# A change to a kernel

A Trainium2 kernel in raw Bass for eight cores. Each change is traced through the code before it is run; then its result is given, and at the end why.

## The inputs

From the reference program:

~~~python
kernel_name = 'mk_adaln_d1_jaxref_1024_30a9f1'
~~~

The reference program's inputs, by name, type and shape, before any split over the cores:

~~~text
L0_attn_x: float32 [8, 4096, 1024]
L0_attn_ln1_w: float32 [1024]
L0_attn_ln1_b: float32 [1024]
L0_attn_q_w: float32 [1024, 1024]
L0_attn_q_b: float32 [1024]
L0_attn_k_w: float32 [1024, 1024]
L0_attn_k_b: float32 [1024]
L0_attn_v_w: float32 [1024, 1024]
L0_attn_v_b: float32 [1024]
L0_attn_o_w: float32 [1024, 1024]
L0_attn_o_b: float32 [1024]
L0_attn_ln2_w: float32 [1024]
L0_attn_ln2_b: float32 [1024]
L0_attn_fc_w: float32 [4096, 1024]
L0_attn_fc_b: float32 [4096]
L0_attn_proj_w: float32 [1024, 4096]
L0_attn_proj_b: float32 [1024]
L0_ffn_w_gate: float32 [4096, 1024]
L0_ffn_w_up: float32 [4096, 1024]
L0_ffn_w_down: float32 [1024, 4096]
L0_c: float32 [8, 1024]
L0_wmod: float32 [1024, 6144]
~~~

## The kernel

This version passes the check below. Parts that the changes do not touch are left out, as marked.

~~~python
import numpy as np
import ml_dtypes
from contextlib import ExitStack
import concourse.bass as bass
import concourse.mybir as mybir
from concourse.bass_utils import run_bass_kernel_spmd
F32 = mybir.dt.float32
BF16 = mybir.dt.bfloat16
F16 = mybir.dt.float16
FP8 = mybir.dt.float8e4
I32 = mybir.dt.int32
I8 = mybir.dt.int8
# ... lines 13 to 18 left out
KC = D // 128
EPS = 1e-5
TTOT = 4096
CX = 256
def build_nc(ttot=TTOT):
    NX = ttot // CX
    NP = NX
    NT = ttot // 128
    nc = bass.Bass("TRN2", target_bir_lowering=False)
    dr = {}
    def din(name, shape, dt=F32):
        dr[name] = nc.dram_tensor(name, list(shape), dt, kind="ExternalInput").ap()
# ... lines 31 to 43 left out
    out = nc.dram_tensor("out", [ttot, D], F32, kind="ExternalOutput").ap()
    def dscr(name, shape, dt):
        return nc.dram_tensor(name, list(shape), dt, kind="Internal").ap()
# ... lines 47 to 59 left out
    def at(name, kib, shape, dt=F32, extra=0):
        return nc.alloc_sbuf_tensor_at(name, list(shape), dt,
                                       offset=BASE + int(kib * 1024) + extra)
    def sem(name):
        return ctx.enter_context(nc.semaphore(name))
# ... lines 65 to 108 left out
    prep = [at("prep%d" % i, 160 + 2 * i, [128, 512]) for i in range(3)]
# ... lines 110 to 145 left out
    def sm(name, shape, dt=F32):
        n = int(np.prod(shape[1:])) * (4 if dt in (F32, I32) else 2)
        n = (n + 31) // 32 * 32
        t = nc.alloc_sbuf_tensor_at(name, list(shape), dt, offset=BASE + small[0])
# ... lines 150 to 173 left out
    rw = sm("rw", [128, 3])
# ... lines 175 to 186 left out
    TR = P[3][:, :].bitcast(BF16)
    XB = [P[0], P[1], P[2]]
    SA, SB, NUM, DEN = P[4], P[5], P[6], P[7]
# ... lines 190 to 192 left out
    UB = [P[1], P[2]]
# ... lines 194 to 220 left out
    ptr_mm = sem("ptr_mm"); pev_out = sem("pev_out")
    fc_mm = sem("fc_mm"); gelu_out = sem("gelu_out")
    pj_mm = sem("pj_mm"); pj_t = sem("pj_t"); pj_g = sem("pj_g"); pj_out = sem("pj_out")
    xp_in = [sem("xp_in%d" % j) for j in range(2)]
    x1_st = [sem("x1_st%d" % j) for j in range(2)]
# ... lines 226 to 232 stand in the diff
    fb_in = sem("fb_in")
    w_in = [sem("w_in%d" % j) for j in range(4)]
    dq_in = sem("dq_in");
    pt_st = [sem("pt_st%d" % b) for b in range(2)]
    a_in = [sem("a_in%d" % b) for b in range(2)]
# ... lines 238 to 241 left out
    s_s = sem("s_s")
# ... lines 243 to 263 left out
    for c in range(NX):
        for sl, kind in enumerate(slots(c)):
            n = slot_number(c, sl)
            if kind == "kq":
                xadd(("kq", c, n), kq_act, 16 * c + 2 * n + 2)
            elif kind == "v":
# ... lines 270 to 296 left out
    FCORD = list(range(16)) + list(range(24, 32)) + list(range(16, 24))
    PJPART = (0, 2, 3, 1)
    def hbt(c, j):
        return hb[(c % 4) * 2 + j]
    def x2_stored(c, j):
        return x2_st[2 * (c % 2) + j], 16 * (c // 2 + 1)
    bg = [[] for _ in range(NP)]
    stats = [("stat", w, b) for w in range(3) for b in range(64)]
# ... lines 305 to 318 stand in the diff
    def share(steps, chunks, room):
        done = 0
        for k, c in enumerate(chunks):
            upto = len(steps) * sum(room[:k + 1]) // sum(room)
            bg[c].extend(steps[done:upto])
            done = upto
    share(stats, list(range(CS + 1)), [5] + [10] * CS)
    tch = list(range(CS + 1, CT + 1))
    share(tern, tch, [6 if c in MODC else 10 for c in tch])
    bgflat = [st for c in range(NP) for st in bg[c]]
# ... lines 329 to 331 left out
    nterns = {}
    tcount = 0
    for q, st in enumerate(bgflat):
        if st[0] == "tern":
            nterns[q] = tcount
            tcount += 1
    def tern_slot(n):
        return n % 4 if n < NFIRST else n % 8
# ... lines 340 to 347 left out
    for n in range(192):
        w, b = tern[n][1:]
        sl = tern_slot(n)
        free = []
        if sl in last_in:
            w0, b0 = tern[last_in[sl]][1:]
            if w0 or g_group(b0)[1] != 1:
                free.append((w8_st[sl], 16 * stored[sl]))
            if w0 == 0:
                free.append((t_sum, 4 * g_group(b0)[0] + 4))
# ... lines 358 to 365 left out
    for q, st in enumerate(bgflat):
# ... lines 367 to 373 left out
    def bg_src(s):
        kind, w, b = s
        if kind == "mod":
# ... lines 377 to 382 left out
    def bg_parts(c):
        lo, hi = bgbase[c], bgbase[c + 1]
        n = hi - lo
        if c == 0:
            cut = [0, 0, 0]
        elif c in MODC:
            cut = [0, 4, 16]
        else:
            cut = [0, n // 4, n // 2]
        rest = n - cut[2]
        cut += [cut[2] + rest // 4, cut[2] + rest // 2, cut[2] + 3 * rest // 4, n]
        return [range(lo + cut[i], lo + cut[i + 1]) for i in range(6)]
# ... lines 395 to 403 left out
    with nc.Block() as block:
        @block.sync
        def _(s):
# ... lines 407 to 545 left out
            def bg_store(q):
                kind, w, b = bgflat[q]
                if kind == "tern":
                    sl = tern_slot(nterns[q])
# ... lines 550 to 561 left out
            def g_store(q):
                kind, w, b = bgflat[q]
                if kind == "tern" and w == 0 and g_group(b)[1] == 3:
                    m = g_group(b)[0]
                    s.wait_ge(t_sum, 4 * m + 4)
                    for x in range(4):
                        s.dma_start(out=scr_g7[m % 4, :, GT1 + x, m // 4, :], in_=tt[x][:]
                                    ).then_inc(tt_st, 16)
            def bg_loads(qs):
                for q in qs:
                    if q >= 3:
                        s.wait_ge(prep_used, q - 2)
                    s.dma_start(out=prep[q % 3][:], in_=bg_src(bgflat[q])
                                ).then_inc(prep_in[q % 3], 16)
# ... lines 576 to 579 left out
            def x1_load(i):
                s.wait_ge(x1_st[i % 2], 16 * (i // 2 + 1))
                if i < 4:
                    last = (2 * NP - 2) % 4
                    s.wait_ge(pj_out, 4 * NP if i in (last, last + 1) else 4 * (NP - 1))
                else:
                    s.wait_ge(f_xq, i - 3)
                s.dma_start(out=x1r[i % 4][:], in_=scr_x1[128 * i:128 * (i + 1), :]
                            ).then_inc(x2_in[i % 4], 16)
# ... lines 589 to 595 left out
            def a_load(i, x):
                tile = 2 * i + x // 2
                s.wait_ge(pt_st[x % 2], 16 * (tile + 1))
                if i == 0:
                    s.wait_ge(f_u, 8 * NT - 12 + 4 * (x // 2))
                elif i == 1:
                    s.wait_ge(f_pq, 4 * NT - 2)
                else:
                    s.wait_ge(g_p, w_after(i - 2, (1, 2, 7, 4)[x]))
                s.dma_start(out=Ap[i % 2][x][:], in_=scr_p[tile, x % 2]
                            ).then_inc(a_in[i % 2], 16)
            for c in range(NP):
                parts = bg_parts(c)
                if c > 0 and c + 1 < NP:
                    x2_load(2 * (c + 1))
                    x2_load(2 * (c + 1) + 1)
                for j in range(2):
                    if c > 0:
                        s.wait_ge(x1_st[j], 16 * c)
                    else:
                        s.wait_ge(*x2_stored(NX - 1, j))
                    s.dma_start(out=xp[j][:], in_=xtile(2 * c + j)).then_inc(xp_in[j], 16)
# ... lines 618 to 623 stand in the diff
                        g_store(q)
                    s.wait_ge(row_st, 64)
                    for sl in range(8):
                        s.wait_ge(w8_st[sl], 16 * stored[sl])
                    s.wait_ge(tt_st, 64 * 16)
# ... lines 629 to 636 stand in the diff
                            s.dma_start(out=Uw[:, 2 * j + h, :, :], in_=scr_u8[j + 4 * h]
                                        ).then_inc(w_in[j], 16)
                    s.wait_ge(fc_mm, 32 * NP)
                    for j in range(2):
                        s.dma_start(out=G7[:, j], in_=scr_g7[j]).then_inc(w_in[j], 16)
                for pi in range(2, 6):
                    bg_loads(parts[pi])
                    for m in range(2):
                        if c == MODC[m] + 1 and pi == 5:
                            s.wait_ge(mod_fix, 17 + m)
                            s.dma_start(out=scr_mod[m:m + 1, :], in_=acc[0:1, :]
                                        ).then_inc(row_st, 16)
                    if pi % 2 == 1:
                        j = (pi - 2) // 2
                        i = 2 * c + j
# ... lines 652 to 657 stand in the diff
            def pt_store(tile, half):
                s.wait_ge(f_pT, 4 * tile + 2 * half + 2)
                s.dma_start(out=scr_p[tile, half], in_=pT[half][:]).then_inc(pt_st[half], 16)
            def dq_load(m):
                if m > 0:
                    s.wait_ge(t_sum, 64 + 4 * m)
                s.dma_start(out=dq[:], in_=scr_dq[:, m]).then_inc(dq_in, 16)
            def dt_store(m):
                s.wait_ge(t_sum, 64 + 4 * m + 4)
                s.dma_start(out=scr_dt[:, m], in_=dt[:]).then_inc(tt_st, 16)
            def d_load(g, group):
                if g == 0:
                    s.wait_ge(tt_st, TT0 + 16 * 16)
                s.wait_ge(g_p, 7 * (group + 1))
                for dst, src in (((DB11, scr_dq[:, :, 0, :]),),
                                 ((DT2, scr_dt[:, :, 1, :]), (DB21, scr_dq[:, :, 2, :])),
# ... lines 674 to 681 stand in the diff
                sums = DM0 <= i < DM0 + 8
                m = 2 * (i - DM0)
                if last:
                    for j in range(4):
                        x1_again(j)
# ... lines 687 to 705 left out
                if more:
                    x1_load(2 * i + 4)
# ... lines 708 to 711 left out
                if more:
                    x1_load(2 * i + 5)
# ... lines 714 to 727 left out
            for i in range(NT // 2):
                more = i + 2 < NT // 2
                if more:
# ... lines 731 to 733 left out
                if more:
# ... lines 735 to 737 left out
                if more:
# ... lines 739 to 741 left out
                if more:
# ... lines 743 to 746 left out
        def _(g):
# ... lines 748 to 830 left out
            def y_mod(t):
# ... lines 832 to 835 left out
                g.tensor_tensor(out=xs[:], in0=xs[:], in1=cb1[:], op=ALU.mult).then_inc(y_h, 1)
# ... lines 837 to 849 left out
            def d_sums(m):
                g.wait_ge(dq_in, 16 * (m + 1))
                if m > 0:
                    g.wait_ge(tt_st, TT0 + 16 * m)
                b11, b12, b21, b22 = (dq[:, y, :] for y in range(4))
                t1, t2, t3, t4 = (dt[:, x, :] for x in range(4))
                g.tensor_tensor(out=t1, in0=b12, in1=b11, op=ALU.subtract, saturate=False
                                ).then_inc(t_sum, 1)
                g.tensor_tensor(out=t3, in0=b22, in1=b12, op=ALU.subtract, saturate=False
                                ).then_inc(t_sum, 1)
                g.wait_ge(t_sum, 64 + 4 * m + 1)
                g.tensor_tensor(out=t2, in0=b22, in1=t1, op=ALU.subtract, saturate=False
                                ).then_inc(t_sum, 1)
                g.wait_ge(t_sum, 64 + 4 * m + 3)
                g.tensor_tensor(out=t4, in0=b21, in1=t2, op=ALU.subtract, saturate=False
                                ).then_inc(t_sum, 1)
# ... lines 866 to 884 left out
        def _(t):
            t.wait_ge(silu_done, 1)
            mb = [P[0], P[1], P[2], P[4]]
            for kc in range(KC):
                t.wait_ge(wm_in[kc % 3], 16 * (kc // 3 + 1))
                for n in range(4):
                    mm = t.matmul(out=mb[n][:], lhsT=siluc[:, kc:kc + 1].broadcast_to((128, 128)),
                                  rhs=wm[kc % 3][:, 512 * n:512 * (n + 1)],
                                  start=(kc == 0), stop=(kc == KC - 1))
                mm.then_inc(wm_used, 1)
            def tr_half(src, r):
                for kc in range(4 * r, 4 * r + 4):
                    o = (kc % 4) * CX
                    for j in range(2):
                        mm = t.transpose(out=TR[:, o + 128 * j:o + 128 * j + 128],
                                         in_=src[j][:, 128 * kc:128 * (kc + 1)],
                                         identity=ident[:])
                return mm
# ... lines 903 to 916 left out
            def xbank(kind, c, i):
                u = xidx[(kind, c, i)]
# ... lines 919 to 922 left out
            def attn_S(a):
# ... lines 924 to 929 left out
                for gi in range(4):
                    g = 4 * st + gi
                    for th, bank, done in ((0, SA, at_SA), (1, SB, at_SB)):
                        mm = t.matmul(out=bank[:, 128 * gi:128 * (gi + 1)],
# ... lines 934 to 936 left out
                        if gi == 3:
                            mm.then_inc(done, 1)
            def attn_ND(a):
# ... lines 940 to 953 left out
                for gi in range(4):
                    for th, smx in ((0, s0), (1, s1)):
                        mm = t.matmul(out=NUM[64 * th:64 * th + 64, 128 * gi:128 * (gi + 1)],
                                      lhsT=Vg[:, 16 * th + 4 * st + gi, :],
                                      rhs=smx[:, 128 * gi:128 * (gi + 1)], start=True, stop=True)
                mm.then_inc(at_nd, 1)
# ... lines 960 to 964 left out
            def o_use(c, n):
# ... lines 966 to 969 left out
                for kc in range(KC):
                    mm = t.matmul(out=bank[:], lhsT=amid[c % 2][:, kc, 128 * j:128 * (j + 1)],
                                  rhs=Wo[:, kc, 512 * hf:512 * (hf + 1)],
                                  start=(kc == 0), stop=(kc == KC - 1))
                mm.then_inc(o_mm, 1)
            def fc_use(c, u, bank):
                xt = xn2T[c % 2]
                for b in range(2):
                    oc = FCORD[2 * u + b]
# ... lines 979 to 986 left out
                    for kc in range(KC):
                        mm = t.matmul(out=bank[:, CX * b:CX * b + CX],
                                      lhsT=Wt[:, kc, f0:f0 + 128], rhs=xt[:, kc, :],
                                      start=(kc == 0), stop=(kc == KC - 1))
                    mm.then_inc(fc_mm, 1)
            for c in range(NX):
# ... lines 993 to 996 left out
                for sl, kind in enumerate(slots(c)):
# ... lines 998 to 1004 left out
                    if kind == "kq":
# ... lines 1006 to 1011 left out
                        for b in range(2):
                            fb = 2 * (n % 4) + b
                            for kc in range(KC):
                                if sl == 0 and b == 0 and kc == 4:
                                    t.wait_ge(ev_out, 8 * c + 8)
                                mm = t.matmul(out=bank[:, CX * b:CX * b + CX],
# ... lines 1018 to 1020 left out
                            mm.then_inc(kq_mm, 1)
                    elif kind == "v":
# ... lines 1023 to 1026 left out
                        for kc in range(KC):
                            mm = t.matmul(out=bank[:], lhsT=xt[:, kc, 128 * j:128 * (j + 1)],
                                          rhs=Wv[:, kc, 512 * hf:512 * (hf + 1)],
                                          start=(kc == 0), stop=(kc == KC - 1))
                        mm.then_inc(v_mm, 1)
# ... lines 1032 to 1058 left out
            def tr_pairs(bank, w0, src, q):
                words = src[:, 1024 * q:1024 * (q + 1)].bitcast(BF16)
# ... lines 1061 to 1071 left out
            def pbank(kind, c, i):
                w = pidx[(kind, c, i)]
# ... lines 1074 to 1076 left out
            def pj_mms(c, u, bank, kcs, first, last):
                j, n = u // 2, u % 2
                for kc in kcs:
                    mm = t.matmul(out=bank[:], lhsT=hid[:, (kc + 16) % 32, 128 * j:128 * (j + 1)],
                                  rhs=PJ[:, kc, 512 * n:512 * (n + 1)],
                                  start=(kc == first), stop=(kc == last))
                return mm
            t.wait_ge(gelu_out, 32)
            for k, r in enumerate(PJPART):
# ... lines 1086 to 1089 left out
                for u in range(4):
                    if k == 0:
                        t.wait_ge(*p0free[u])
                    mm = pj_mms(0, u, P0B[u], range(8 * r, 8 * r + 8), 0, 15)
                    if k == 3:
                        mm.then_inc(pj_mm, 1)
                        if u in (0, 2):
                            tr_p(1, u // 2)
            for c in range(1, NP):
                t.wait_ge(pev_out, 8 * c + 8)
                for u in range(16):
                    fc_use(c, u, pbank("f", c, u))
                    if c == CS + 1 and u == 9:
                        t.wait_ge(sum_step, 1)
                        t.matmul(out=P[7][:, 0:3], lhsT=onecol[:].broadcast_to((128, 128)),
                                 rhs=ptot[:], start=True, stop=True).then_inc(sum_mm, 1)
                for u in range(4):
# ... lines 1107 to 1113 left out
                                     rhs=acc[:, 256 * u:256 * u + 512], start=True, stop=True
                                     ).then_inc(mod_mm, 1)
                    bank = pbank("p", c, u)
                    if u == 0:
                        for q in range(8):
                            t.wait_ge(gelu_out, 32 * c + 4 * q + 4)
# ... lines 1120 to 1129 stand in the diff
                    if u < 2 and c + 1 < NP:
                        tr_p(c + 1, u)
            def tr_act(tile, half):
                hh = 2 * tile + half
                i, y = tile // 2, tile % 2
                t.wait_ge(f_pq, 8 * i + max(PQ[y, 2 * half], PQ[y, 2 * half + 1]))
                if i == NT // 2 - 1:
                    bank = LASTB[2 * y + half]
                    if 2 * y + half == 1:
                        t.wait_ge(pev_out, 8 * NP + NT)
                    elif y == 1:
                        t.wait_ge(f_p, 8 * NT)
                else:
                    bank = P[7]
                if hh == 0:
                    t.wait_ge(mod_ev, 8)
                else:
                    t.wait_ge(f_pT, 2 * hh)
                tr_pairs(bank, 0, pqb[y], 2 * half)
                tr_pairs(bank, 512, pqb[y], 2 * half + 1).then_inc(f_tp, 1)
            def g_product(bank, lhs, j, x, first=True):
                for r in range(4):
                    mm = t.matmul(out=bank[:], lhsT=lhs[:, r, :], rhs=G7[:, j, x, r, :],
                                  start=(first and r == 0), stop=(r == 3),
                                  skip_group_check=not first)
                mm.then_inc(g_p, 1)
            X, V, Z, W = WB[0]
            for i in range(NT // 2):
# ... lines 1158 to 1160 left out
                more = i + 1 < NT // 2
                for j in range(4):
# ... lines 1163 to 1170 left out
                    if i > 0 and j == 1:
                        tr_act(2 * i - 2, 0)
                    elif i > 0 and j == 3:
                        tr_act(2 * i - 1, 1)
                    if j == 0:
                        t.wait_ge(s_s, 4 * i + 2)
# ... lines 1177 to 1184 left out
                    if j == 0:
                        t.wait_ge(s_s, 4 * i + 3)
# ... lines 1187 to 1192 left out
                    g_product(X, A12, j, GB21, first=False)
                    if j == 0:
                        t.wait_ge(s_s, 4 * i + 4)
# ... lines 1196 to 1199 left out
                    if i > 0 and j == 2:
                        tr_act(2 * i - 1, 0)
                    for y in range(4):
# ... lines 1203 to 1207 left out
                        for kc in range(KC):
                            mm = t.matmul(out=UB[l % 2][:], lhsT=(XA, XB2)[y // 2][:, kc, :],
                                          rhs=Uw[:, 2 * j + y % 2, kc, :],
                                          start=(kc == 0), stop=(kc == KC - 1))
                        mm.then_inc(f_u, 1)
                        if more and j == 3 and y == 0:
                            tr_xq(2 * i + 2)
                            tr_xq(2 * i + 3)
                        if i > 0 and j == 1 and y == 1:
                            tr_act(2 * i - 2, 1)
            def product(bank, lhs, rhs, first=True):
                for m in range(16):
                    mm = t.matmul(out=bank[:], lhsT=lhs[:, m, :], rhs=rhs[:, m, :],
                                  start=(first and m == 0), stop=(m == 15),
                                  skip_group_check=not first)
                mm.then_inc(g_p, 1)
            for i in range(NT // 2):
# ... lines 1225 to 1237 left out
                product(X, A11, DB11)
                t.wait_ge(s_s, 2 * NT + 4 * i + 3)
                if i == 0:
                    t.wait_ge(w_in[1], 48 + 32)
                    t.wait_ge(f_c, 4 * NG - 1)
# ... lines 1243 to 1253 stand in the diff
                    t.wait_ge(f_c, 4 * NG + 3 * (i - 2) + 1)
                product(W, S1, DT1)
                if i == 0:
                    t.wait_ge(f_c, 4 * NG)
                    tr_act(NT - 2, 1)
                elif i >= 2:
                    t.wait_ge(f_c, 4 * NG + 3 * (i - 2) + 3)
# ... lines 1261 to 1272 stand in the diff
        def _(v):
            v.memset(ones64[:], 1.0)
            v.memset(onecol[:], 1.0)
            v.memset(epsc[:], EPS)
            v.memset(halfc[:], -0.5).then_inc(init_done, 1)
# ... lines 1278 to 1291 left out
            def ln_center(i):
# ... lines 1293 to 1296 left out
                v.scalar_tensor_tensor(out=hbt(c, j)[:], in0=xr[j][:], scalar=mv[j][:, 0:1],
                                       in1=g1[:], op0=ALU.subtract, op1=ALU.mult
                                       ).then_inc(ln_t, 1)
            def ln_scale(i):
# ... lines 1301 to 1303 left out
                v.scalar_tensor_tensor(out=hbt(c, j)[:], in0=hbt(c, j)[:], scalar=rs[j][:],
                                       in1=sa[:], op0=ALU.mult, op1=ALU.add).then_inc(ln_h, 1)
# ... lines 1306 to 1317 left out
            def ln_nbias(i):
# ... lines 1319 to 1322 left out
                v.scalar_tensor_tensor(out=nb[j][:], in0=mv2[j][:, 0:1], scalar=-1.0,
                                       in1=rs2[j][:], op0=ALU.mult, op1=ALU.mult
# ... lines 1325 to 1348 left out
            def p_nbias(i):
# ... lines 1350 to 1355 left out
                v.scalar_tensor_tensor(out=nb[j][:], in0=mv[j][:, 0:1], scalar=-1.0,
                                       in1=rs[j][:], op0=ALU.mult, op1=ALU.mult
# ... lines 1358 to 1410 left out
            def masks(a):
# ... lines 1412 to 1414 left out
                v.tensor_tensor(out=Sm[0][:], in0=SA[:], in1=mask[:], op=ALU.mult
                                ).then_inc(at_mask, 1)
                v.wait_ge(at_SB, a + 1)
                v.tensor_tensor(out=Sm[1][:], in0=SB[:], in1=mask[:], op=ALU.mult
                                ).then_inc(at_mask, 1)
            def quotient(a):
# ... lines 1421 to 1430 left out
                v.tensor_tensor(
# ... lines 1432 to 1435 left out
                    op=ALU.mult).then_inc(at_num, 1)
# ... lines 1437 to 1444 left out
            def ga_step(q):
# ... lines 1446 to 1448 left out
                if q % 16 < 2:
                    v.tensor_scalar(out=dst, in0=gring[q % 4][:], scalar1=siluc[:, 0:1],
                                    scalar2=None, op0=ALU.mult).then_inc(gx_step, 1)
                else:
                    v.wait_ge(gx_step, q - 1)
                    v.scalar_tensor_tensor(out=dst, in0=gring[q % 4][:],
                                           scalar=siluc[:, kc:kc + 1], in1=dst, op0=ALU.mult,
                                           op1=ALU.add).then_inc(gx_step, 1)
            def signed(dst, f0):
                for hf in range(2):
                    hs = slice(512 * hf, 512 * (hf + 1))
                    v.scalar_tensor_tensor(out=gsc[0][:], in0=dst[:, hs], scalar=-1.0,
                                           in1=dst[:, hs], op0=ALU.mult, op1=ALU.max
                                           ).then_inc(mod_fix, 1)
                    v.tensor_scalar(out=gsc[1][:], in0=dst[:, hs], scalar1=0.0, scalar2=2.0,
                                    op0=ALU.is_ge, op1=ALU.mult).then_inc(mod_fix, 1)
# ... lines 1465 to 1468 left out
                    v.scalar_tensor_tensor(out=dst[:, hs], in0=gsc[1][:], scalar=-1.0,
                                           in1=gsc[0][:], op0=ALU.add, op1=ALU.mult
# ... lines 1471 to 1581 left out
            def g_sums(m, q):
# ... lines 1583 to 1585 left out
                if m > 0:
                    v.wait_ge(tt_st, 64 * m)
                v.tensor_tensor(out=t1[:], in0=b12[:], in1=b11[:], op=ALU.subtract, saturate=False
                                ).then_inc(t_sum, 1)
                v.tensor_tensor(out=t3[:], in0=b22[:], in1=b12[:], op=ALU.subtract, saturate=False
                                ).then_inc(t_sum, 1)
                v.wait_ge(t_sum, 4 * m + 1)
                v.tensor_tensor(out=t2[:], in0=b22[:], in1=t1[:], op=ALU.subtract, saturate=False
                                ).then_inc(t_sum, 1)
                v.wait_ge(t_sum, 4 * m + 3)
                v.tensor_tensor(out=t4[:], in0=b21[:], in1=t2[:], op=ALU.subtract, saturate=False
                                ).then_inc(t_sum, 1)
            def bg_step(q):
                kind, w, b = bgflat[q]
                v.wait_ge(prep_in[q % 3], 16 * (q // 3 + 1))
                src = prep[q % 3]
                if kind == "mod":
# ... lines 1603 to 1605 left out
                    if b < 2:
# ... lines 1607 to 1609 left out
                        v.tensor_scalar(out=dst, in0=src[:], scalar1=siluc[:, 0:1], scalar2=None,
                                        op0=ALU.mult).then_inc(acc_step, 1)
                    else:
                        v.wait_ge(acc_step, k - 1)
                        v.scalar_tensor_tensor(out=dst, in0=src[:], scalar=siluc[:, kc:kc + 1],
                                               in1=dst, op0=ALU.mult, op1=ALU.add
                                               ).then_inc(acc_step, 1)
                    v.wait_ge(acc_step, k + 1)
                    v.sem_inc(prep_used, 1)
                elif kind == "stat":
                    v.tensor_reduce(out=psums[:, 64 * w + b:64 * w + b + 1], in_=src[:], axis=AX,
                                    op=ALU.add, apply_absolute_value=True).then_inc(prep_used, 1)
# ... lines 1622 to 1630 stand in the diff
                        v.wait_ge(row_st, 64)
                    v.tensor_scalar(out=pf8[tern_slot(n)][:], in0=si, scalar1=1.0, scalar2=-1.0,
                                    op0=ALU.min, op1=ALU.max, saturate=False
                                    ).then_inc(prep_used, 1)
                    if w == 0 and g_group(b)[1] == 3:
                        g_sums(g_group(b)[0], q)
# ... lines 1637 to 1642 left out
            def pj_evac(c, u):
# ... lines 1644 to 1655 left out
                v.tensor_tensor(out=xs, in0=xs, in1=gat[:, hs], op=ALU.mult).then_inc(pj_g, 1)
# ... lines 1657 to 1668 left out
            def y_stats(tl):
                y = tl % 2
                xs = x1r[tl % 4]
                v.wait_ge(x2_in[tl % 4], 8 * NP + 16 * (tl // 4 + 1))
                if tl >= 2:
                    v.wait_ge(ln_ag, LN0 + tl - 1)
                v.bn_stats(out=yst[y][:, 0, :], in_=xs[:, 0:512])
                v.bn_stats(out=yst[y][:, 1, :], in_=xs[:, 512:1024]).then_inc(ln_st, 1)
# ... lines 1677 to 1682 left out
            def y_nbias(tl):
# ... lines 1684 to 1687 left out
                v.scalar_tensor_tensor(out=ynb[y][:], in0=ymv[y][:, 0:1], scalar=-1.0,
                                       in1=yrs[y][:], op0=ALU.mult, op1=ALU.mult
                                       ).then_inc(ln_nb, 1)
            def y_max(tl):
                y = tl % 2
                v.wait_ge(y_h, 2 * tl + 2)
                if tl >= 2:
                    v.wait_ge(f_sc, 6 * (tl - 1))
                v.tensor_reduce(out=fm_[y][:], in_=x1r[tl % 4][:], axis=AX, op=ALU.max,
                                apply_absolute_value=True).then_inc(f_sc, 1)
            def y_factors(tl):
                y = tl % 2
                v.wait_ge(f_sc, 6 * tl + 1)
                v.tensor_scalar(out=fm_[y][:], in0=fm_[y][:], scalar1=1e-5, scalar2=None, op0=ALU.max
                                ).then_inc(f_sc, 1)
                v.wait_ge(f_sc, 6 * tl + 2)
                v.reciprocal(out=fr_[y][:], in_=fm_[y][:]).then_inc(f_sc, 1)
                v.tensor_scalar(out=gs[:, tl:tl + 1], in0=fm_[y][:], scalar1=mw[:, 0:1],
                                scalar2=1.0 / 127.0, op0=ALU.mult, op1=ALU.mult).then_inc(f_sc, 1)
                v.tensor_scalar(out=us[:, tl:tl + 1], in0=fm_[y][:], scalar1=mw[:, 1:2],
                                scalar2=1.0 / 127.0, op0=ALU.mult, op1=ALU.mult).then_inc(f_sc, 1)
                v.wait_ge(f_sc, 6 * tl + 3)
                if tl >= 2:
                    v.wait_ge(f_xq, tl - 1)
                v.tensor_scalar(out=fs_[y][:], in0=fr_[y][:], scalar1=127.0, scalar2=None,
                                op0=ALU.mult).then_inc(f_sc, 1)
            def x_sum(i, x):
                XA, XB2 = XAB[i % 2]
                S1, S2, S3, S4 = S4x[i % 2]
                if x == 0:
# ... lines 1718 to 1722 left out
                    v.tensor_tensor(out=S1[:], in0=XB2[:, 0:4, :], in1=XB2[:, 4:8, :], op=ALU.add
                                    ).then_inc(s_s, 1)
                elif x == 1:
                    v.wait_ge(s_s, 4 * i + 1)
                    v.tensor_tensor(out=S2[:], in0=S1[:], in1=XA[:, 0:4, :], op=ALU.subtract
                                    ).then_inc(s_s, 1)
                elif x == 2:
                    v.tensor_tensor(out=S3[:], in0=XA[:, 0:4, :], in1=XB2[:, 0:4, :],
                                    op=ALU.subtract).then_inc(s_s, 1)
                else:
                    v.wait_ge(s_s, 4 * i + 2)
                    v.tensor_tensor(out=S4[:], in0=XA[:, 4:8, :], in1=S2[:], op=ALU.subtract
                                    ).then_inc(s_s, 1)
            for c in range(NP):
                parts = bg_parts(c)
# ... lines 1738 to 1742 left out
                else:
# ... lines 1744 to 1750 left out
                    for q in parts[0]:
# ... lines 1752 to 1755 left out
                    for q in parts[1]:
                        bg_step(q)
                    if c == CS + 1:
                        v.wait_ge(sum_mm, 1)
                        v.tensor_scalar(out=mw[:], in0=P[7][:, 0:3], scalar1=1.0 / float(D * INNER),
                                        scalar2=1e-5, op0=ALU.mult, op1=ALU.max
                                        ).then_inc(sum_step, 1)
                        v.wait_ge(sum_step, 2)
                        v.reciprocal(out=rw[:], in_=mw[:]).then_inc(sum_step, 1)
                        v.wait_ge(sum_step, 3)
# ... lines 1766 to 1768 left out
                else:
                    for step in (y_stats, y_aggr, y_nbias):
                        step(0)
                        step(1)
                for u in range(4):
# ... lines 1774 to 1787 stand in the diff
                    v.wait_ge(prep_used, bgbase[c + 1])
                    v.tensor_reduce(out=ptot[:], in_=psums[:, :].rearrange("p (w b) -> p w b", w=3),
                                    axis=AX, op=ALU.add).then_inc(sum_step, 1)
            def e_sum(k):
                v.wait_ge(g_p, 7 * k + 2)
# ... lines 1793 to 1813 left out
            def p_block(k, y):
# ... lines 1815 to 1822 left out
                v.tensor_tensor(out=pb_[y // 2][:, 512 * n:512 * (n + 1)],
                                in0=(gS, gK, gE[k % 2], gF)[y][:], in1=UB[l % 2][:], op=ALU.mult
# ... lines 1825 to 1832 left out
            def p_scale(tl):
# ... lines 1834 to 1838 left out
                v.tensor_scalar(out=pM[y][:], in0=pM[y][:], scalar1=us[:, tl:tl + 1], scalar2=1e-5,
                                op0=ALU.mult, op1=ALU.max).then_inc(f_M, 1)
                v.wait_ge(f_M, 6 * tl + 2)
                v.reciprocal(out=pr_[y][:], in_=pM[y][:]).then_inc(f_M, 1)
                v.tensor_scalar(out=sc[:, tl:tl + 1], in0=pM[y][:], scalar1=mw[:, 2:3],
                                scalar2=1.0 / 127.0, op0=ALU.mult, op1=ALU.mult).then_inc(f_M, 1)
# ... lines 1845 to 1847 left out
                v.tensor_scalar(out=pfac[y][:], in0=pr_[y][:], scalar1=us[:, tl:tl + 1],
                                scalar2=127.0, op0=ALU.mult, op1=ALU.mult).then_inc(f_M, 2)
            def a_sum(i, x):
                A11, A12, A21, A22, S1, S2, S4 = Ap[i % 2]
                if x == 0:
# ... lines 1853 to 1859 left out
                    v.tensor_tensor(out=S1[:], in0=A21[:], in1=A22[:], op=ALU.add
                                    ).then_inc(s_s, 1)
                elif x == 1:
                    v.tensor_tensor(out=A21[:], in0=A11[:], in1=A21[:], op=ALU.subtract
                                    ).then_inc(s_s, 1)
                elif x == 2:
                    v.wait_ge(s_s, 2 * NT + 4 * i + 1)
                    if i >= 2:
                        v.wait_ge(g_p, w_after(i - 2, 6))
                    v.tensor_tensor(out=S2[:], in0=S1[:], in1=A11[:], op=ALU.subtract
                                    ).then_inc(s_s, 1)
                else:
                    v.wait_ge(s_s, 2 * NT + 4 * i + 3)
# ... lines 1873 to 1876 left out
                    v.tensor_tensor(out=S4[:], in0=A12[:], in1=S2[:], op=ALU.subtract
                                    ).then_inc(s_s, 1)
            def d_out(k, src, tile, n):
# ... lines 1880 to 1883 left out
                v.scalar_tensor_tensor(out=yb[:], in0=src[:], scalar=sc[:, tile:tile + 1],
                                       in1=gbt[:, hs], op0=ALU.mult, op1=ALU.mult
# ... lines 1886 to 1918 left out
            for i in range(NT // 2):
                k = 4 * i
                ta, tb = 2 * i + 2, 2 * i + 3
                more = i + 1 < NT // 2
# ... lines 1923 to 1928 left out
                    p_max(k - 1, 3)
                c12_sum(k)
                c21_sum(k)
                if i > 0:
                    p_scale(2 * i - 1)
# ... lines 1934 to 1945 stand in the diff
                if more:
                    y_aggr(ta)
                    y_aggr(tb)
                c12_sum(k + 1)
                c21_sum(k + 1)
                p_block(k + 1, 0)
                p_max(k + 1, 0)
                if more:
                    y_nbias(ta)
# ... lines 1955 to 1960 left out
                if more:
                    y_max(ta)
                c12_sum(k + 2)
                c21_sum(k + 2)
                if more:
                    y_factors(ta)
# ... lines 1967 to 1970 left out
                if more:
                    y_max(tb)
                h_sum(k + 3)
                if more:
                    y_factors(tb)
# ... lines 1976 to 1981 left out
                if more:
# ... lines 1983 to 1998 left out
        def _(a):
            a.wait_ge(cfm_in, 16)
            a.preload_act_table_set("silu_and_others")
            a.activation(out=siluc[:], in_=cfm[:], func=AF.Silu).then_inc(silu_done, 1)
            a.wait_ge(consts_in, 16 * NCONST)
            def xn_tile(i):
# ... lines 2005 to 2008 left out
                a.activation(out=xn[j][:], in_=hbt(c, j)[:], func=AF.Identity, bias=nb[j][:],
                             scale=rs2[j][:]).then_inc(xn_out, 1)
            def xn2_tile(i):
# ... lines 2012 to 2018 left out
                a.activation(out=xn2[j][:], in_=x2r[i % 4][:], func=AF.Identity, bias=nb[j][:],
                             scale=rs[j][:]).then_inc(xn2_out, 1)
            def evac(c, kc):
                o = (kc % 4) * CX
                a.wait_ge(tr_mm, 2 * c + kc // 4 + 1)
                a.activation(out=xnT[c % 2][:, kc, :], in_=TR[:, o:o + CX], func=AF.Identity,
                             bias=ln1b[:, kc:kc + 1], scale=ln1w[:, kc:kc + 1]
                             ).then_inc(ev_out, 1)
            def evac_p(c, kc):
                o = (kc % 4) * CX
                a.wait_ge(ptr_mm, 2 * c + kc // 4 + 1)
                a.activation(out=xn2T[c % 2][:, kc, :], in_=TR[:, o:o + CX], func=AF.Identity,
                             bias=ln2b[:, kc:kc + 1], scale=ln2w[:, kc:kc + 1]
                             ).then_inc(pev_out, 1)
            def recip(m):
# ... lines 2034 to 2038 left out
                a.activation(out=rec[:], in_=rec[:], func=AF.Exp, scale=-1.0).then_inc(at_rec, 1)
# ... lines 2040 to 2053 left out
            def evac4(c, r):
                for kc in range(4 * r, 4 * r + 4):
                    if c < NX:
                        evac(c, kc)
                    else:
                        evac_p(0, kc)
            a.preload_act_table_set("natural_log_exp_and_others")
# ... lines 2061 to 2064 left out
            for c in range(NX):
# ... lines 2066 to 2090 left out
                    evac4(c + 1, 0)
                exp_relu(c, 6)
                if c == 0:
                    evac4(c + 1, 1)
                exp_relu(c, 7)
                if c > 0:
# ... lines 2097 to 2104 stand in the diff
                    else:
                        bank = PB[pidx[("f", c, u)] % 6]
                    a.wait_ge(fc_mm, 32 * c + 2 * u + 2)
                    if c == 0 and u == 8:
                        for j in range(2):
                            a.wait_ge(*x2_stored(NX - 3, j))
                    for b in range(2):
# ... lines 2112 to 2122 stand in the diff
                                        "p (a t e) -> p a e t", t=128, e=2),
                                    func=AF.Identity)
            def xh_tile(tl):
                xs = x1r[tl % 4]
                a.wait_ge(ln_nb, LN0 + tl + 1)
                a.activation(out=xs[:], in_=xs[:], func=AF.Identity, bias=ynb[tl % 2][:],
                             scale=yrs[tl % 2][:]).then_inc(xn2_out, 1)
            def xq_tile(tl):
# ... lines 2131 to 2135 left out
                a.activation(out=xq[tl % 2][:], in_=x1r[tl % 4][:], func=AF.Identity,
                             scale=fs_[tl % 2][:]).then_inc(f_xq, 1)
# ... lines 2138 to 2147 left out
            def x_copy(k):
# ... lines 2149 to 2153 left out
                a.activation(out=gE[k % 2][:], in_=WB[0][0][:], func=AF.Identity).then_inc(f_e, 1)
            def w_copy(k):
# ... lines 2156 to 2158 left out
                a.activation(out=gF[:], in_=WB[0][3][:], func=AF.Identity).then_inc(f_e, 1)
            def silu11(k):
# ... lines 2161 to 2163 left out
                a.activation(out=gS[:], in_=WB[0][0][:], func=AF.Silu,
                             scale=gs[:, k // 4 * 2:k // 4 * 2 + 1]).then_inc(f_sg, 1)
            def silu_in(k, y):
# ... lines 2167 to 2174 left out
                a.activation(out=buf[:], in_=buf[:], func=AF.Silu, scale=gs[:, tl:tl + 1]
                             ).then_inc(f_sg, 1)
            def quant(tl, q):
# ... lines 2178 to 2183 left out
                a.activation(out=pqb[y][:, 1024 * q:1024 * (q + 1)],
                             in_=pb_[y][:, 1024 * q:1024 * (q + 1)], func=AF.Identity,
                             scale=pfac[y][:]).then_inc(f_pq, 1)
# ... lines 2187 to 2191 left out
                    a.wait_ge(pj_out, 4 * NP)
                bank = P[7] if tl < NT - 2 else LASTB[2 * (tl % 2) + half]
                unpack(pT[half][:, 8 * h:8 * h + 8, :], bank, 256 * h).then_inc(f_pT, 1)
            def e1_copy(i):
                a.wait_ge(g_p, w_after(i, 1))
# ... lines 2197 to 2209 stand in the diff
                for j in range(4):
                    k = 4 * i + j
                    x_copy(k)
                    if i > 0:
                        if j == 0:
                            quant(ta - 2, 2)
                        else:
                            pT_part(*((ta - 2, 0), (ta - 2, 1), (tb - 2, 1))[j - 1], 0)
                    w_copy(k)
                    if i > 0:
                        if j == 0:
                            quant(ta - 2, 1)
                        else:
                            pT_part(*((ta - 2, 0), (ta - 2, 1), (tb - 2, 1))[j - 1], 1)
                    silu11(k)
                    if more and j == 3:
# ... lines 2226 to 2228 left out
                    if i > 0 and j == 0:
                        quant(tb - 2, 0)
                        quant(tb - 2, 2)
                        quant(ta - 2, 3)
                    if j == 1:
                        if i > 0:
                            quant(tb - 2, 1)
                        if more:
                            xh_tile(ta + 2)
# ... lines 2238 to 2240 left out
                    if j == 2:
# ... lines 2242 to 2244 left out
                        if more:
                            xq_tile(ta + 2)
                    if j == 3:
                        if more:
                            xqT_tile(ta + 2)
                            xqT_tile(tb + 2)
                        quant(ta, 0)
# ... lines 2252 to 2291 left out
def kernel(**inputs):
# ... lines 2293 to 2296 left out
    res = run_bass_kernel_spmd(nc, in_maps, core_ids=list(range(ncores)))
    outs = [np.asarray(res.results[b]["out"]) for b in range(ncores)]
    return np.stack(outs, axis=0).astype(np.float32)
~~~

## The check

Each version is built for the chip and then run in the instruction-level simulator with its race detector on. The run must end, and the outputs must be finite and agree with the reference within bounds. A version can fail by a data race, a semaphore race, a deadlock, NaN or inf, wrong values, a read of memory that it has not written, or a refusal by the build. The simulator fills memory that was never written with NaN and refuses most reads of bytes that still belong to an earlier tile.

## Change 1, to the kernel above

~~~diff
--- before.py
+++ after.py
@@ -226,7 +226,7 @@
     prep_in = [sem("prep_in%d" % i) for i in range(3)]
     prep_used = sem("prep_used"); prep_int = sem("prep_int")
     w8_st = [sem("w8_st%d" % i) for i in range(8)]
-    t_sum = sem("t_sum"); tt_st = sem("tt_st")
+    t_sum = sem("t_sum"); prep_act = sem("prep_act"); tt_st = sem("tt_st")
     acc_step = sem("acc_step"); mod_mm = sem("mod_mm"); mod_ev = sem("mod_ev")
     mod_fix = sem("mod_fix"); row_st = sem("row_st")
     sum_step = sem("sum_step"); sum_mm = sem("sum_mm")
@@ -305,14 +305,14 @@
     ud = [("tern", w, b) for w in (1, 2) for b in range(64)]
     gq = [("tern", 0, 8 * (r + 4 * (y // 2)) + cc + 4 * (y % 2))
           for r in range(4) for cc in range(4) for y in range(4)]
-    NFIRST = 85
+    NFIRST = 74
     tern = ud[:NFIRST]
     rest = ud[NFIRST:]
     for m in range(16):
         tern += gq[4 * m:4 * m + 4]
         tern += rest[len(rest) * m // 16:len(rest) * (m + 1) // 16]
     CT = NP - 2
-    CS = (CT + 1) * 7 // 16
+    CS = (CT + 1) * 6 // 16
     MODC = [CS + 1, CS + 3]
     for m in range(2):
         bg[MODC[m]].extend([("mod", m + 1, kc * 2 + hf) for kc in range(8) for hf in range(2)])
@@ -618,6 +618,8 @@
                 bg_loads(parts[0])
                 bg_loads(parts[1])
                 if c == NP - 1:
+                    x1_load(0)
+                    x1_load(1)
                     for q in range(len(bgflat) - 4, len(bgflat)):
                         if q >= len(bgflat) - 3:
                             bg_store(q)
@@ -629,8 +631,6 @@
                     for t, r in ((sbt, 0), (cb1, 1), (gbt, 2)):
                         s.dma_start(out=t[:], in_=scr_mod[r:r + 1, :].partition_broadcast(128)
                                     ).then_inc(fb_in, 16)
-                    x1_load(0)
-                    x1_load(1)
                     s.wait_ge(fc_mm, 32 * (NP - 1) + 16)
                     for j in range(4):
                         for h in range(2):
@@ -652,6 +652,8 @@
                         s.wait_ge(pj_out, 4 * c + 2 * j + 2)
                         s.dma_start(out=scr_x1[128 * i:128 * (i + 1), :], in_=xp[j][:]
                                     ).then_inc(x1_st[j], 16)
+            x1_load(2)
+            x1_load(3)
             s.wait_ge(pj_mm, 4 * NP)
             for j in range(2, 4):
                 s.dma_start(out=G7[:, j], in_=scr_g7[j]).then_inc(w_in[j], 16)
@@ -674,8 +676,6 @@
                                  ((DT1, scr_dt[:, :, 0, :]), (DT3, scr_dt[:, :, 2, :])),
                                  ((DB22, scr_dq[:, :, 3, :]), (DT4, scr_dt[:, :, 3, :])))[g]:
                     s.dma_start(out=dst[:], in_=src).then_inc(w_in[g], 16)
-            x1_load(2)
-            x1_load(3)
             for i in range(NT // 2):
                 last = i == NT // 2 - 1
                 more = 2 * i + 4 < NT
@@ -1120,10 +1120,10 @@
                             mm = pj_mms(c, u, bank, FCORD[4 * q:4 * q + 4], FCORD[0], FCORD[31])
                     else:
                         if c == NP - 1 and u == 2:
-                            pj_mms(c, u, bank, FCORD[:24], FCORD[0], FCORD[31])
+                            pj_mms(c, u, bank, FCORD[:8], FCORD[0], FCORD[31])
                             tr_xq(0)
                             tr_xq(1)
-                            mm = pj_mms(c, u, bank, FCORD[24:], FCORD[0], FCORD[31])
+                            mm = pj_mms(c, u, bank, FCORD[8:], FCORD[0], FCORD[31])
                         else:
                             mm = pj_mms(c, u, bank, FCORD, FCORD[0], FCORD[31])
                     mm.then_inc(pj_mm, 1)
@@ -1243,11 +1243,10 @@
                 elif i >= 2:
                     t.wait_ge(f_c, 4 * NG + 3 * (i - 2) + 2)
                 product(V, S2, DT2)
-                if i == 0:
-                    tr_act(NT - 2, 0)
                 t.wait_ge(f_e, 2 * NG + i + 1)
                 product(X, A12, DB21, first=False)
                 if i == 0:
+                    tr_act(NT - 2, 0)
                     t.wait_ge(w_in[2], 48 + 32)
                     t.wait_ge(f_e, 2 * NG)
                 elif i >= 2:
@@ -1261,12 +1260,11 @@
                 product(Z, S3, DT3)
                 if i == 0:
                     tr_act(NT - 1, 0)
+                    tr_act(NT - 1, 1)
                     t.wait_ge(w_in[3], 48 + 32)
                 t.wait_ge(s_s, 2 * NT + 4 * i + 4)
                 t.wait_ge(w_u, 3 * i + 1)
                 product(V, S4, DB22)
-                if i == 0:
-                    tr_act(NT - 1, 1)
                 t.wait_ge(w_u, 3 * i + 3)
                 product(Z, A22, DT4)
         @block.vector
@@ -1622,9 +1620,12 @@
                 else:
                     n = nterns[q]
                     si = src[:, :].bitcast(I32)
-                    v.tensor_scalar(out=si, in0=src[:], scalar1=rw[:, w:w + 1], scalar2=None,
-                                    op0=ALU.mult).then_inc(prep_int, 1)
-                    v.wait_ge(prep_int, n + 1)
+                    if n < NFIRST:
+                        v.tensor_scalar(out=si, in0=src[:], scalar1=rw[:, w:w + 1], scalar2=None,
+                                        op0=ALU.mult).then_inc(prep_int, 1)
+                        v.wait_ge(prep_int, n + 1)
+                    else:
+                        v.wait_ge(prep_act, n - NFIRST + 1)
                     for rel, val in tern_free[n]:
                         v.wait_ge(rel, val)
                     if n == NFIRST:
@@ -1774,14 +1775,16 @@
                     for m in range(2):
                         if c == MODC[m] + 1 and u % 2 == 0:
                             mod_finish(m + 1, u // 2)
+                    if c == NP - 1 and u == 0:
+                        y_max(0)
+                        y_factors(0)
                     pj_evac(c, u)
                     for q in parts[2 + u]:
                         bg_step(q)
                     if c == NP - 1 and u == 0:
-                        for tl in range(2):
-                            y_max(tl)
-                            y_factors(tl)
-                    if c == NP - 1 and u == 2:
+                        y_max(1)
+                        y_factors(1)
+                    if c == NP - 1 and u == 1:
                         for x in range(4):
                             x_sum(0, x)
                 if c == CS:
@@ -1934,12 +1937,14 @@
                 for y in range(2):
                     p_block(k, y)
                     p_max(k, y)
-                if more:
+                if more and i > 0:
                     y_stats(ta)
                 for y in range(2, 4):
                     p_block(k, y)
                     p_max(k, y)
                 e_sum(k + 1)
+                if i == 0:
+                    y_stats(ta)
                 if more:
                     y_stats(tb)
                 h_sum(k + 1)
@@ -2097,8 +2102,18 @@
                     evac4(c + 1, 1)
                 if c > 0:
                     recip(a0 + 3)
+            def bg_round(q):
+                kind, w, b = bgflat[q]
+                if kind == "tern" and nterns[q] >= NFIRST:
+                    src = prep[q % 3]
+                    a.wait_ge(prep_in[q % 3], 16 * (q // 3 + 1))
+                    a.wait_ge(sum_step, 4)
+                    a.activation(out=src[:, :].bitcast(I32), in_=src[:], func=AF.Identity,
+                                 scale=rw[:, w:w + 1]).then_inc(prep_act, 1)
             a.preload_act_table_set("gelu_and_others")
             for c in range(NP):
+                parts = bg_parts(c)
+                first = list(parts[0]) + list(parts[1])
                 for u in range(16):
                     if c == 0:
                         bank = XB[xidx[("f", 0, u)] % 3]
@@ -2112,11 +2127,20 @@
                         oc = FCORD[2 * u + b]
                         a.activation(out=hid[:, (oc + 16) % 32, :], in_=bank[:, CX * b:CX * b + CX],
                                      func=AF.Gelu, bias=fcb[:, oc:oc + 1]).then_inc(gelu_out, 1)
+                    if u >= 4:
+                        for q in first[len(first) * (u - 4) // 12:len(first) * (u - 3) // 12]:
+                            bg_round(q)
                 if c + 1 < NP:
                     xn2_tile(2 * (c + 1))
                     xn2_tile(2 * (c + 1) + 1)
-                    for kc in range(KC):
-                        evac_p(c + 1, kc)
+                    for r in range(2):
+                        for q in parts[2 + r]:
+                            bg_round(q)
+                        for kc in range(4 * r, 4 * r + 4):
+                            evac_p(c + 1, kc)
+                    for pi in range(4, 6):
+                        for q in parts[pi]:
+                            bg_round(q)
             def unpack(out, bank, w0):
                 return a.activation(out=out.rearrange("p (a e) t -> p a e t", e=2),
                                     in_=bank[:, w0:w0 + 256].bitcast(I8).rearrange(
@@ -2197,13 +2221,13 @@
                 if i > 0:
                     a.wait_ge(w_u, 3 * i - 2)
                 a.activation(out=e1[:], in_=WB[i % 2][0][:], func=AF.Identity).then_inc(f_e, 1)
-            a.preload_act_table_set("silu_and_others")
             xh_tile(0)
             xh_tile(1)
             xq_tile(0)
             xq_tile(1)
             xqT_tile(0)
             xqT_tile(1)
+            a.preload_act_table_set("silu_and_others")
             for i in range(NT // 2):
                 ta, tb = 2 * i, 2 * i + 1
                 more = i + 1 < NT // 2
~~~

### Trace

1. The hunks in order.
 - `prep_act` is a new semaphore.
 - `NFIRST` goes 85 to 74, and `CS` uses 6/16 instead of 7/16. These move `tern`, `tern_slot`, `MODC` and `bg`.
 - `x1_load(0)` and `x1_load(1)` move ahead of the last stores (`x1r`, `x2_in`). `x1_load(2)` and `x1_load(3)` move to just after the chunk loop.
 - The PE split of the `u == 2` projection goes from 24 to 8.
 - `tr_act` calls move in the last phase (`LASTB`, `f_tp`).
 - DVE `bg_step` skips its rounding for `n >= NFIRST` and waits on `prep_act`.
 - `y_max`/`y_factors` split around `pj_evac`; `x_sum(0, x)` moves to `u == 1`.
 - `y_stats(ta)` moves for `i == 0`.
 - ACT gets `bg_round`, called in the fc loop and between `evac_p` halves. It touches `prep`, `rw`, `prep_in`, `sum_step`, `prep_act`.
 - The silu preload moves below the first `xqT_tile` calls.

2. Schedule numbers. `ttot` = 4096 gives NP = 16 and CT = 14. CS was 15*7//16 = 6 and is now 90//16 = 5. `MODC` = [6, 8]; `tch` = chunks 6 to 14 with rooms 6, 10, 6, 10, 10, 10, 10, 10, 10, sum 82. `len(steps)` is 192: 74 + 64 + 54. The upper bounds are 192*6//82 = 14, then 37, 51, 74 (192*32//82) at the end of chunk 9. So tern 74 is the first tern of chunk 10.

3. Does `if n == NFIRST: v.wait_ge(row_st, 64)` still come after its producers? The mod rows are stored at `c == MODC[m] + 1 and pi == 5`, chunks 7 and 9. Tern 74 belongs to chunk 10, whose loads follow that store on the sync queue. DVE runs `mod_finish` for m = 1 in chunk 9, before it. No cycle appears here.

4. `prep` hand-off. Sync loads `prep[q % 3]` after `prep_used >= q - 2`, so DVE step q-3 is complete. ACT waits `prep_in[q % 3] >= 16 * (q // 3 + 1)`, rewrites `src` in place and increments `prep_act`. DVE waits `prep_act >= n - NFIRST + 1`: n = 74 waits 1, n = 191 waits 118. ACT visits q in order through parts 0 to 5, so its increments match n. The DVE read is ordered after the ACT write, and the next load after the DVE read.

5. Operand legality of `bg_round`. Input, output and the [128, 1] `scale` are in SBUF, and the Trainium skill's ScalarE page allows scale as a per-partition pointer. Identity is listed with a 1-ulp budget, and copy and identity are described as filler in every set, so the gelu set holds it. The skill does not say how the int32 conversion rounds on this engine. Nothing is found against it here.

6. Who meets the third wait, `a.wait_ge(sum_step, 4)`? The printed increments of `sum_step` are these.
 - At the end of chunk CS = 5, `v.tensor_reduce(out=ptot[:], ...).then_inc(sum_step, 1)`: value 1. PE waits for 1 before its sum matmul.
 - In chunk 6, `v.tensor_scalar(out=mw[:], ...).then_inc(sum_step, 1)`: value 2.
 - After `v.wait_ge(sum_step, 2)`, `v.reciprocal(out=rw[:], in_=mw[:]).then_inc(sum_step, 1)`: value 3.
 - Then `v.wait_ge(sum_step, 3)`, which is where the DVE side stops waiting.
 Each site runs once, because its guard is `c == CS` or `c == CS + 1`. The printed total is 3.

7. Could another increment supply the fourth? Lines 1766 to 1768, which follow `v.wait_ge(sum_step, 3)`, are left out, as are others on DVE. The printed chain is closed without them: `rw` is complete at 3, the DVE's terns use `rw` after that wait, and no printed line refers to a value of 4 except the new one. On the printed lines, 4 is never reached.

8. Consequence. The first round that applies is q for tern 74, in chunk 10. ACT stands at the wait in its fc loop after some u >= 4. Chunk 10 holds 192*42//82 - 74 = 98 - 74 = 24 terns. `cut` is [0, 6, 12], so `first` has 12 entries and u = 4 takes `first[0:1]`. ACT stops after the gelu of u = 4. DVE waits `prep_act >= 1`. PE fills its free banks for chunk 10 and then stops, since `gelu_out` no longer rises; the projection needs `gelu_out` 32*10 + 4q + 4. Sync waits for `pj_out`. Nothing can restart them.

9. If the value were reached, is the rest free of cycles? Rounds of parts[2] and parts[3] wait on loads that sync issues after `prep_used` and, from pi = 4, after `pj_out >= 4c + 2`. DVE's `pj_evac(c, 0)` and `pj_evac(c, 1)` need `pj_mm`, and all gelus of c are already done. `evac_p` comes before the parts 4 and 5 rounds, so PE's `pev_out` wait is served. No cycle here.

10. `x1_load(0)` at chunk 15: `last` = 30 % 4 = 2, so i = 0 waits `pj_out >= 60`, all of chunk 14. That is reached without any later sync instruction. `x1_load(2)` waits 64, issued after the loop's stores. Both close as to order; the overlay of `x1r` is left out.

11. PE split and DVE order. `tr_xq(0)`, `tr_xq(1)` inside u = 2 depend on `xq_tile`, thus on `y_factors(1)`, which follows `pj_evac(15, 0)`. DVE then does `pj_evac(15, 1)` and `x_sum`, which needs the transposes inside PE's u = 2; PE issues those without `pj_evac` of 2. The bank lines are left out. No printed cycle.

12. The `tr_act` moves keep their order (NT-2,0), (NT-2,1), (NT-1,0), (NT-1,1), so `f_tp` counts stay. The wait of half 1 is `pev_out >= 8 * NP + NT` and for y = 1 `f_p >= 8 * NT`; their producers and the `LASTB` banks are partly left out. `y_stats(ta)` for i = 0 keeps `ta` before `tb`. The silu preload moves past Identity calls only, which every set holds.

13. Weighing. The fault met first, and on every schedule, is the ACT wait for `sum_step` 4 against three printed increments; it stops the kernel in chunk 10. The remaining doubt is an increment in lines left out. The forecast is a hang.

Verdict before the run: it deadlocks (chance of passing: 24 in 100).

### Result

The version deadlocked.

~~~text
DeadlockException: Deadlock detected!
simulate(): machine quiescent with 5 timeline(s) still parked — deadlock:
  Core 0: ACT is stuck at I-35336 (EventSemaphore, just before kernel.py:2111): sum_step (Sem215) is 3 and must be >= 4. Everything found on this core that adds to it has run; DVE I-26890 (Reciprocal, kernel.py:1765) is the last in program order.
  Core 0: PL is stuck at I-3537 (EventSemaphore, just before kernel.py:757): ln_ag (Sem123) is 56 and must be >= 57. DVE I-27765 (BNStatsAggregate, kernel.py:1346) would add 1, but comes 178 instructions after I-27587, where DVE is stuck; 39 more instructions would add to it.
  Core 0: DVE is stuck at I-27587 (EventSemaphore, just before kernel.py:1633): prep_act (Sem208) is 0 and must be >= 1. ACT I-35337 (Activation, kernel.py:2111) would add 1, but comes 1 instruction after I-35336, where ACT is stuck; 117 more instructions would add to it.
  Core 0: PE is stuck at I-14190 (EventSemaphore, just before kernel.py:988): gelu_out (Sem185) is 330 and must be >= 332. ACT I-35339 (Activation, kernel.py:2128) would add 1, but comes 3 instructions after I-35336, where ACT is stuck; 181 more instructions would add to it.
  Core 0: SP is stuck at I-1808 (EventSemaphore, just before kernel.py:574): prep_used (Sem197) is 298 and must be >= 299. DVE I-27590 (TensorScalarPtr, kernel.py:1633) would add 1, but comes 3 instructions after I-27587, where DVE is stuck; 117 more instructions would add to it.
~~~

## Trying a fix

Steps 6 to 8 found this fault. The message agrees: ACT stands at `sum_step` 3, needing 4, and the last adder on the core is the DVE reciprocal that writes `rw`. DVE, PE, SP and PL only follow. The wait in `bg_round` must ask for 3, the count at which `rw` is complete.

~~~diff
--- before.py
+++ after.py
@@ -2108,5 +2108,5 @@
                     src = prep[q % 3]
                     a.wait_ge(prep_in[q % 3], 16 * (q // 3 + 1))
-                    a.wait_ge(sum_step, 4)
+                    a.wait_ge(sum_step, 3)
                     a.activation(out=src[:, :].bitcast(I32), in_=src[:], func=AF.Identity,
                                  scale=rw[:, w:w + 1]).then_inc(prep_act, 1)
~~~

The reciprocal's own increment brings `sum_step` to 3, so ACT reads `rw` only after it is written, and the 118 rounds feed `prep_act`. The risk is a second fault behind the first: the int32 rounding on ACT, the earlier `x1_load` calls, or the moved `tr_act` and `x_sum` calls, whose guards are partly left out. Steps 9 to 12 found no cycle there, so a pass is the more likely end. Chance of passing: 85 in 100.

The patched version failed with a data race.

~~~text
RaceCondition: Single-core race (core 0)
WRITE(Ap0_1_174) without proper synchronization with prior op READ(Ap0_1_174) which is DVE instruction #3061, but this WRITE is only synchronized with DVE instructions through #3060. The current op is SDMA packets on HWDGE queue of SP (qSPDynamicHW) engines 0,1,2,3,4,5,6,7,8,9,10,11,12,13,14,15 (#1301 on engine 0).
Prior Instruction I-32379 : DVE TensorTensor out=[dt.float16@Ap0_6_179_set:[[2048, 128], [1, 2048]]] in=[dt.float16@Ap0_1_174_set:[[2048, 128], [1, 2048]], dt.float16@Ap0_5_178_set:[[2048, 128], [1, 2048]]] op=AluOpType.subtract  update:S[s_s]++1
Current Instruction I-2770 :  SP DMACopy out=[dt.float16@Ap0_1_174_set:[[2048, 128], [1, 2048]]] in=[dt.float16@scr_p_set+2359296:[[2048, 128], [1, 2048]]] queue=qSPDynamicHW mode=Copy oob_is_err=True cce_op=AluOpType.bypass single_packet=False ant_dge_precooked=True  update:S[a_in0]+=16
~~~

### A second try, on top of the first

The first fault is gone: the wait for `sum_step` no longer stops ACT, and another fault shows. `scr_p` offset 2359296 is 9 x 262144, tile 4, half 1: `a_load(2, 1)`, refilling A12 of `Ap[0]`. It waits only for the PE product `product(X, A12, DB21, first=False)` of i = 0. DVE's `a_sum(0, 3)` also reads A12, and PE waits for its `s_s` count, 2 * NT + 4, only later, before `product(V, S4, DB22)`. Before the change `tr_act(NT - 1, 1)` stood behind that wait of PE; its count `f_tp` likely carried the DVE read through ACT's `f_pT` to sync. Moving it ahead of the wait removed that order. The load must wait for the second reader itself. A wait in `a_load` keeps the moved `tr_act` and holds no PE product; it covers every i >= 2. A11 and A22 are read by earlier sums.

~~~diff
--- before.py
+++ after.py
@@ -603,4 +603,6 @@
                 else:
                     s.wait_ge(g_p, w_after(i - 2, (1, 2, 7, 4)[x]))
+                    if x == 1:
+                        s.wait_ge(s_s, 2 * NT + 4 * (i - 2) + 4)
                 s.dma_start(out=Ap[i % 2][x][:], in_=scr_p[tile, x % 2]
                             ).then_inc(a_in[i % 2], 16)
~~~

`x_sum` adds 2 * NT in all and each `a_sum` round adds 4, so the new count is the S4 sum of round i - 2, the last DVE read of A12. The race-free kernel already had that order, so the wait should close no cycle. What may remain is a second loss of order from the moved `tr_act` calls, in the `LASTB` banks or the A11 load, whose surrounding waits are left out. Chance of passing: 76 in 100.

The patched version passed the check.

The run confirms both waits together in the simulator; the patched version was not run on a chip. The patch cures both faults: ACT waits for a reachable count, and the load waits for the reader itself. The second try said that `a_load(2, 1)` waits only for the PE product; it also waits for `pt_st[1]`, the store of the block that it loads, and that did not order the DVE read either. The patch gives up no moved line, but holds `a_load(i, 1)` for every i >= 2, while the race was shown only for i = 2. That `tr_act(NT - 1, 1)` carried the old order rests on left-out lines; no run tested that move alone.

## Why change 1 failed

A wait above the total of all increments can never be met. The rule comes from the code and the message. Before the change no printed ACT line read `rw` in the background rounds: DVE did the rounding itself, after its own `v.wait_ge(sum_step, 3)`. A chip would hang as well, since the debugging page of the Trainium skill lists an unsatisfiable semaphore wait as a cause of hangs.

The second fault has another rule: a load that refills a buffer must be ordered after every engine's last read of it. A12 has a reader on PE and one on DVE, and a count of PE products covers the DVE read only if PE waited, directly or through other engines, for that read before the counted product. The kernel before the change passed without a wait on `s_s` in `a_load`, so some chain of waits ordered the load there, through the PE count or through another wait of sync. The move of `tr_act(NT - 1, 1)` ahead of PE's wait for `s_s` likely cut it.

The trace in hindsight. Steps 6 to 8 decided the forecast, and the message confirms their count and the place where ACT stops.
One sentence of step 8 is false: sync does not wait for `pj_out`. The message has SP parked on `prep_used` >= 299, the wait in `bg_loads` for q = 301, three loads after tern 74 (q = 298). The verdict does not turn on it.
Step 7 rested on left-out lines; the message settles that doubt, naming the Reciprocal as the last increment found.
Step 5's open rounding doubt is settled only for the simulator, by the patched version, which keeps the activation.
Step 12 checked that the `tr_act` calls keep their order among themselves, but not which PE waits they moved ahead of. The trace did not examine `a_load`. The first try's run, with only the `sum_step` wait mended, ended in a race on A12 there. Steps 10 and 11 leaned on left-out lines; the patched version keeps those moves and passed.

To carry over. When a change moves work to another engine and adds a wait on an existing semaphore, count every increment of that semaphore over the whole run and compare the total with the awaited value. When it moves a call past a wait, ask also which later reuse of a buffer relied on that wait standing ahead of a counted instruction.
